# A change to a kernel

A Trainium2 kernel in raw Bass. Each change is traced through the code before it is run; then its result is given, and at the end why.

## The inputs

The reference program's inputs, by name, type and shape:

~~~text
x: float32 [4, 256, 128]
cond_1024: float32 [4, 128]
L0_cond_W_mod: float32 [128, 768]
L0_cond_b_mod: float32 [768]
L0_cond_W_qkv: float32 [128, 3072]
L0_cond_W_out: float32 [1024, 128]
L0_cond_b_out: float32 [128]
L0_cond_W1: float32 [128, 512]
L0_cond_b1: float32 [512]
L0_cond_W2: float32 [512, 128]
L0_cond_b2: float32 [128]
L1_cond_w_norm1: float32 [128]
L1_cond_t1_w1: float32 [128, 128]
L1_cond_t1_b1: float32 [128]
L1_cond_t1_w2: float32 [128, 256]
L1_cond_t1_b2: float32 [256]
L1_cond_w_norm2: float32 [128]
L1_cond_t2_w1: float32 [128, 128]
L1_cond_t2_b1: float32 [128]
L1_cond_t2_w2: float32 [128, 256]
L1_cond_t2_b2: float32 [256]
L1_cond_wq: float32 [128, 128]
L1_cond_bq: float32 [128]
L1_cond_wk: float32 [128, 128]
L1_cond_bk: float32 [128]
L1_cond_wv: float32 [128, 128]
L1_cond_bv: float32 [128]
L1_cond_wo: float32 [128, 128]
L1_cond_bo: float32 [128]
L1_cond_w_gate: float32 [128, 512]
L1_cond_w_up: float32 [128, 512]
L1_cond_w_down: float32 [512, 128]
L2_cond_wi: float32 [128, 128]
L2_cond_ni: float32 [128]
L2_cond_wf: float32 [128, 128]
L2_cond_nf: float32 [128]
L2_cond_wg: float32 [128, 128]
L2_cond_ng: float32 [128]
L2_cond_wo: float32 [128, 128]
L2_cond_no_: float32 [128]
L2_cond_gn: float32 [128]
L2_cond_wm1: float32 [1024, 128]
L2_cond_nm1: float32 [128]
L2_cond_wm2: float32 [128, 512]
L2_cond_nm2: float32 [512]
L2_cond_wa0: float32 [128, 128]
L2_cond_na0: float32 [128]
L2_cond_wa1: float32 [1152, 128]
L2_cond_na1: float32 [128]
L2_cond_wa2: float32 [128, 576]
L2_cond_na2: float32 [576]
L2_cond_wa3: float32 [768, 128]
L2_cond_ba3: float32 [768]
L2_cond_na3: float32 [128]
L2_cond_wr: float32 [768]
L2_cond_wa4: float32 [768, 768]
L2_cond_ba4: float32 [768]
L2_cond_na4: float32 [768]
L3_cond_norm_g: float32 [128]
L3_cond_norm_b: float32 [128]
L3_cond_Wq: float32 [128, 128]
L3_cond_bq: float32 [128]
L3_cond_Wk: float32 [128, 128]
L3_cond_bk: float32 [128]
L3_cond_Wv: float32 [128, 128]
L3_cond_bv: float32 [128]
L3_cond_emb_W: float32 [128, 256]
L3_cond_emb_b: float32 [256]
L3_cond_sn_g: float32 [128]
L3_cond_sn_b: float32 [128]
L3_cond_out_W: float32 [128, 128]
L3_cond_out_b: float32 [128]
~~~

## The kernel

This version passes the check below. Parts that the changes do not touch are left out, as marked.

~~~python
import concourse.bass as bass
import numpy as np
from concourse import mybir
from contextlib import ExitStack
F32 = mybir.dt.float32
BF16 = mybir.dt.bfloat16
F32R = mybir.dt.float32r
ALU = mybir.AluOpType
ACT = mybir.ActivationFunctionType
AX = mybir.AxisListType.X
P = 128
NB, SEQ = 4, 256
QT = SEQ // P
TT_ = NB * QT
TOK = NB * SEQ
H = 16
DH0, DH1 = 64, 8
INNER = H * DH0
# ... lines 19 to 30 left out
W1, W1N = columns([("t1w1", P), ("t1w2", 2 * P), ("t2w1", P), ("t2w2", 2 * P), ("qkv", 3 * P), ("wo", P),
                   ("gate", FF), ("up", FF), ("down", FF)])
W2, W2N = columns([("wa0", P), ("wa1", 2 * ADA), ("wa3", OUT6), ("wa4", 6 * OUT6), ("wi", P), ("wf", P),
                   ("wg", P), ("wo", P), ("wm1", 2 * FF), ("wm2", FF)])
# ... lines 35 to 42 left out
QUANT = [("wa0", P * P), ("wa1", 2 * ADA * P), ("wa2", ADA * P), ("wa3", OUT6 * P), ("wa4", OUT6 * OUT6),
         ("wi", P * P), ("wf", P * P), ("wg", P * P), ("wo", P * P), ("wm1", 2 * FF * P), ("wm2", FF * P)]
# ... lines 45 to 47 left out
SUMS += [("wi", 0, P), ("wf", 0, P), ("wg", 0, P), ("wo", 0, P), ("wm1", 0, 2 * FF), ("wm2", 0, FF)]
TABLES = [("cos", QT * 2 * DH1), ("sin", QT * 2 * DH1), ("ident", P), ("blocks", P),
          ("sel", NB * P), ("inv_n", 11), ("msel", 2 * P)]
def cond_seq_kernel(nc, x, w0, w1, w2, wa2, w3, col, row, adr, tab, out):
    ctx = ExitStack()
    with ctx:
        sems = {}
        def S(name):
            if name not in sems:
                sems[name] = ctx.enter_context(nc.semaphore(name))
            return sems[name]
        def sb(name, shape, dt=F32):
            return ctx.enter_context(nc.sbuf_tensor(name, shape, dt))
        w0s, w1s, w3s = sb("w0s", [P, W0N]), sb("w1s", [P, W1N]), sb("w3s", [P, W3N])
# ... lines 62 to 71 left out
        def part(t, at, name, a=0, b=None):
            s, e = at[name]
            return t[:, s + a:(e if b is None else s + b)]
# ... lines 75 to 78 left out
        xT = sb("xT", [P, TOK])
# ... lines 80 to 103 left out
        nmax = sb("nmax", [P, NB * H // 8, QT, 8])
        rrec = sb("rrec", [P, 2, H])
# ... lines 106 to 115 left out
        with ExitStack() as ctx_area:
            qaT = placed("qaT", [P, 4, TOK], F32R)
            kaT = placed("kaT", [P, 4, TOK], F32R)
            mT = placed("mT", [P, 2, SEQ], F32R)
            nmx = placed("nmx", [P, QT, P], F32R)
            msel = placed("msel", [P, 2 * P], F32R)
        LAYER1_END = 8 * TOK + 2 * SEQ + QT * P + 2 * P
        AREA = H * SEQ + 8 * SEQ + QT * INNER + 3 * QT * SEQ + 2 * QT * SEQ + QT * INNER + 8 * SEQ
# ... lines 124 to 126 left out
        qk, turned, vz, oT, a4row, a4use = views(area[:, LAYER1_END:], (2, 2 * P), (2 * P,), (TT_, VW), (4, SEQ), (OUT6,), (OUT6,))
        qT, kT, vs, pT = views(area[:, :], (2, 8 * SEQ), (2, 8 * SEQ), (2, QT * INNER), (4, QT * SEQ))
        prob, aT = views(big[:, :], (4, QT * SEQ), (8 * SEQ,))
# ... lines 130 to 149 left out
        pT1 += [tab_[:, 8 + i * 4:12 + i * 4, :].rearrange("p t d -> p (t d)") for i in range(2)]
        qka = big[:, 0:2048].rearrange("p (i t d) -> p i t d", i=2, t=QT)
        junk1, = views(areab[:, 2 * (LAYER1_END + 6 * P + TT_ * VW + 4 * SEQ):], (2, FF))
        aT1 = [xT[:, 0:512], xT[:, 512:1024]]
        A4_AT = (W2N + 6 * P) // 2
        a4 = [a4use[0:NB, :], a4row[0:NB, :], w0s[0:NB, A4_AT:A4_AT + 2 * ADA]]
        params = adrs[:, 0:OUT6]
        w2q = w0s[:, :].bitcast(BF16)[:, 0:W2N]
        wa2q = w0s[0:AC, :].bitcast(BF16)[:, W2N:W2N + 6 * P]
        bank = [ctx.enter_context(nc.psum_tensor(f"bank{i}", [P, 512], F32)) for i in range(8)]
        bankb = [b[:, :].bitcast(BF16) for b in bank]
        block = ctx.enter_context(nc.Block())
        def row_bc(r, n):
            return r.unsqueeze(1).to_broadcast([r.shape[0], n, r.shape[1]])
        def two(i):
            return bank[i][:, :].rearrange("p (t d) -> p t d", d=P)
        ADA_NAMES = ["wa0", "wa1", "wa2", "wa3", "wa4"]
        ADA_DEVIATIONS = {"wa0": P, "wa1": P, "wa2": ADA, "wa3": P, "wr": OUT6, "wa4": OUT6}
        DEVIATIONS = {"n1a": (1e-5, P), "n1b": (1e-5, P), "n2a": (1e-6, P), "h2": (1e-8, P), "oo": (1e-5, P),
                      "o2": (1e-8, P), "n2b": (1e-6, P), "m2": (1e-8, P), "hh": (1e-8, FF), "n3": (1e-5, P),
                      "n3y": (1e-5, P)}
        STATS = ["n2a", "n2b", "n3", "n3y"]
        SQUARED = [tag for tag in DEVIATIONS if tag not in STATS]
        NORMS = ["n0a", "n0b", "n1a", "n1b", "n3", "n3y"]
        WHOLE = [("wf", 0), ("wf", 1), ("wi", 0), ("wi", 1), ("wg", 0), ("wg", 1), ("wo", 0), ("wo", 1),
                 ("wm1", 0), ("wm1", 1)]
        PLACE = {"wi": 0, "wf": 1, "wg": 2, "wo": 0, "wm1": 0}
        def dev_index(tag):
            return list(DEVIATIONS).index(tag)
        def half_of(half):
            return range(4 * half, 4 * half + 4)
        def nth(tags, tag, half):
            return 2 * list(tags).index(tag) + half + 1
        ADA_SHAPE = {"wa0": (1, P, P), "wa1": (1, P, 2 * ADA), "wa2": (6, AC, P), "wa3": (1, P, OUT6),
                     "wa4": (6, P, OUT6)}
        def ada_weight(name, ch, lo, hi):
            if name == "wa2":
                return wa2q[:, ch * P + lo:ch * P + hi]
            width = {"wa0": P, "wa1": 2 * ADA, "wa3": OUT6, "wa4": OUT6}[name]
            return part(w2q, W2, name, ch * width + lo, ch * width + hi)
        def splits(width):
            return [(lo, min(lo + 384, width)) for lo in range(0, width, 384)]
        WEAVE = {"wa0": 0, "wa1": 11, "wa2": 27, "wa3": 38, "wr": 52, "wa4": 55}
        USE, TOP, WORTH, SCALE, CLIP, TURN, TAKE, PRODUCT, RESULT = 2, 3, 4, 5, 6, 7, 8, 9, 10
# ... lines 194 to 200 stand in the diff
        UNITS = 12
        UNIT_STEP = [(0, 1), (2, 3), (), (4, 5), (6, 7), (8, 9), (10,), (11,)]
        SUM_STEP = 9
        def unit_bank(i):
            return 4 + i % 4 if i < 8 else 7
        def unit_taken(i):
            b, j = i // UNITS, i % UNITS
            if j < 4:
                return "a0_qv", 8 * b + j + 1
            if j < 8:
                return "a0_k", 4 * b + j - 3
            return "a0_qv", 8 * b + j - 3
        def step_units(s):
            b, j = s // 8 + 1, s % 8
            if s < 8:
                return [8 + 2 * s, 9 + 2 * s]
            return [b * UNITS + u for u in UNIT_STEP[j]] if b < NB else []
        def ada_pieces(name):
            return sum(len(splits(ADA_SHAPE[n][2])) for n in ADA_NAMES[:ADA_NAMES.index(name)])
        def at_step(i, first, every, count):
            n = (i - first) // every
            return [n] if i >= first and (i - first) % every == 0 and n < count else []
        def octet(i, offset):
            return at_step(i, offset, 8, NH // 8)
        def quad(i, offset):
            return at_step(i, offset, 4, NH // 4)
        def out_tile(i, offset):
            return [2 * b + q for q in range(QT) for b in at_step(i, offset + q, H, NB)]
        QKV_STEP, ROPE_STEP, HIGH_STEP, LOW_STEP, PART_STEP = (1, 3), (2, 4), (7, 8), (8, 9), (9, 10, 11, 12)
        def of_batch(i, steps):
            b, j = i // H + 1, i % H
            return [len(steps) * b + n for n, at in enumerate(steps) if at == j and b < NB]
        def shared_uses():
            uses = [("qkv", t) for t in range(QT)] + [("part", n) for n in range(4)]
            for i in range(STEPS):
                uses += [("max", o) for o in octet(i, MAX_TURN)]
                uses += [("qkv", t) for t in of_batch(i, QKV_STEP)]
                uses += [("part", n) for n in of_batch(i, PART_STEP)]
                uses += [("out", n) for n in out_tile(i, OUT_TURN)]
                uses += [("att", 0)] if i == ATT_TURN else []
                uses += [("wo", 0)] if i == ATT_OUT else []
            return uses + [("att", 1), ("wo", 1)]
        SHARED = shared_uses()
        SHARED_TAKEN = {"qkv": "a1_qkv", "part": "a1_taken", "max": "a1_mTs", "out": "a1_norm", "att": "a1_aT",
                        "wo": "a1_add"}
        def shared_bank(kind, n):
            return 6 - SHARED.index((kind, n)) % 2
        def shared_taken(kind, n):
            use = SHARED.index((kind, n))
            return (SHARED_TAKEN[SHARED[use - 2][0]], SHARED[use - 2][1] + 1) if use >= 2 else ("xT", 2 * NB + 2)
        def parts_of(i, low, dt):
            t = qka[:, i].rearrange("p t (h r d) -> p (t h) r d", r=4, d=DH1)
            t = t[:, :, low::2, :] if i == 0 else t[:, :, 2 * low:2 * low + 2, :]
            return t.bitcast(dt) if dt is not F32 else t
        def head_rows(n):
            return slice(32 * (n % 4), 32 * (n % 4) + 32)
        SRC = {"wa0": part(adrs, ADR, "c"), "wa1": a4[2][:, 0:P], "wa2": a4[0][:, 0:ADA], "wa3": a4[2][:, 0:P],
               "wr": a4[0][:, 0:OUT6], "wa4": a4[2][:, 0:OUT6]}
        DST = {"wa0": a4[2], "wa1": a4[2], "wa2": a4[2], "wa3": a4[0], "wa4": params}
        def m1_bank(u):
            return u if u < 8 else (u - 6) % 8
        def part_place(n):
            b, i, c = n // 4, n // 2 % 2, n % 2
            return (qaT, kaT)[i][:, 2 * c:2 * c + 2, b * SEQ:(b + 1) * SEQ]
        def hi_of(i, dt=F32R):
            return parts_of(i, 0, dt)
        def lo_of(i):
            return parts_of(i, 1, F32R)
        def rope_of(i, b):
            return tab_[:, 4 * i + b % 2 * QT:4 * i + b % 2 * QT + QT, :].rearrange("p t (h d) -> p (t h) d", d=DH1)
        @block.sync
        def _(sp):
            sp.dma_start(cols[:, :], col).then_inc(S("col_in"), 16)
            sp.dma_start(xs[:, :, :], x.rearrange("(t p) d -> p t d", p=P)).then_inc(S("x_in"), 16)
# ... lines 275 to 281 left out
            sp.dma_start(w1s[:, :], w1).then_inc(S("w1_in"), 16)
# ... lines 283 to 292 left out
        def _(pool):
# ... lines 294 to 357 left out
            for name in ("wg", "wo", "wm1", "wm2"):
# ... lines 359 to 370 left out
        def _(act):
# ... lines 372 to 375 left out
            def modulated(tag, half, scale, bias, f=ACT.Identity):
                act.wait_ge(S("normed_T"), nth(NORMS, tag, half))
                for b in (2 * half, 2 * half + 1):
                    acti(xT[:, b * SEQ:(b + 1) * SEQ], bank[6 + half][:, (b % 2) * SEQ:(b % 2 + 1) * SEQ],
                         f, scale=scale(b), bias=bias(b)).then_inc(S("xT"), 1)
# ... lines 381 to 401 left out
            def exponents(n):
# ... lines 403 to 405 left out
                for q in range(QT):
                    e = acti(prob[:, n % 4, q, :], bank[n % 4][:, q * SEQ:(q + 1) * SEQ], ACT.Exp,
                             bias=nmax0[:, n % 4, q:q + 1], accum_out=rsum0[:, n % 4, q:q + 1])
                e.then_inc(S("a0_exp"), 1)
            def take_outputs0(p):
                act.wait_ge(S("a0_PV"), p + 1)
                acti(aT[:, p % 8, :], bank[6][:, 0:SEQ], ACT.Copy).then_inc(S("a0_aT"), 1)
# ... lines 413 to 451 left out
            act.wait_ge(S("x_ready"), 1)
# ... lines 453 to 455 left out
            act.wait_ge(S("x_ready"), 2)
            squares("n1a", 1, lambda t: xs[:, t, :], junk1)
            modulated("n1a", 1, lambda b: ada1[:, 0, b:b + 1], lambda b: ada1[:, 1, b:b + 1])
            def high_parts(m):
# ... lines 460 to 463 left out
                acti(hi_of(i), rope_of(i, b).unsqueeze(2).to_broadcast([P, QT * H, 2, DH1]), ACT.Copy
                     ).then_inc(S("a1_hi"), 1)
            def take_part(n):
                act.wait_ge(S("a1_part"), n + 1)
                acti(part_place(n), bank[shared_bank("part", n)][:, :].rearrange("p (g t) -> p g t", g=2), ACT.Copy
                     ).then_inc(S("a1_taken"), 1)
# ... lines 470 to 478 left out
            def ada_result(name, s):
                act.wait_ge(S("ada_worth"), ADA_NAMES.index(name) + 1)
                lo, hi = splits(ADA_SHAPE[name][2])[s]
                act.wait_ge(S("ada_mm"), ada_pieces(name) + s + 1)
                acti(DST[name][:, lo:hi], bank[7][0:NB, 0:hi - lo], ACT.Copy, scale=a4s[:, 5:6]
                     ).then_inc(S("ada_piece"), 1)
            def weave(i):
                if i == WEAVE["wa2"] - 1:
                    act.wait_ge(S("ada_piece"), ada_pieces("wa2"))
                    acti(a4[0][:, 0:ADA], a4[2][:, 0:ADA], ACT.Silu).then_inc(S("silu_row"), 1)
                for name in ADA_NAMES:
                    s = i - WEAVE[name]
                    if s == 0 and name == "wa0":
                        act.wait_ge(S("silu_row"), 1)
                        ada_square(name)
                    if s == 0 and name in ("wa1", "wa3"):
                        act.wait_ge(S("ada_piece"), ada_pieces(name))
                        ada_square(name)
                    if s == 0 and name in ("wa2", "wa4"):
                        act.wait_ge(S("ada_src"), {"wa2": 1, "wa4": 3}[name])
                        ada_square(name)
                    for p in at_step(s, RESULT, 2, len(splits(ADA_SHAPE[name][2]))):
                        ada_result(name, p)
                if i == WEAVE["wr"]:
                    act.wait_ge(S("ada_src"), 2)
                    ada_square("wr")
            def exponents1(n):
                act.wait_ge(S("a1_ST"), n + 1)
                if n >= 6:
                    act.wait_ge(S("a1_PV"), (n - 6) // 4 + 1)
                acti(pT1[n % 6], bank[2 + n % 2][:, :], ACT.Exp).then_inc(S("a1_exp"), 1)
            def take_max(o):
                act.wait_ge(S("a1_mT"), o + 1)
                acti(mT[:, o % 2, :], bank[shared_bank("max", o)][:, 0:SEQ], ACT.Copy).then_inc(S("a1_mTs"), 1)
            def take_values(g):
                act.wait_ge(S("a1_PV"), g + 1)
                if g >= 4:
                    act.wait_ge(S("a1_oT"), QT * (g // 4))
                acti(oT[:, g % 4, :], bank[4][:, 0:SEQ], ACT.Copy).then_inc(S("a1_o"), 1)
            def take_outputs(half):
                act.wait_ge(S("a1_aTmm"), half + 1)
                acti(aT1[half], bank[shared_bank("att", half)][:, :], ACT.Copy).then_inc(S("a1_aT"), 1)
            def norm1b(half):
# ... lines 522 to 531 stand in the diff
                    high_parts(m)
                for n in of_batch(i - 1, PART_STEP):
                    take_part(n)
                if i == ATT_TAKE:
                    take_outputs(0)
                weave(i)
            def take_par(pieces):
                for k in pieces:
                    act.wait_ge(S("par_mm"), k + 1)
                    acti(par[:, k // 2, k % 2 * 384:(k % 2 + 1) * 384], bank[2 + k % 3][:, 0:384], ACT.Copy
                         ).then_inc(S("par"), 1)
            norm1b(0)
            take_outputs(1)
            take_par(range(3))
            modulated("n1b", 0, lambda b: ada1[:, 2, b:b + 1], lambda b: ada1[:, 3, b:b + 1])
            norm1b(1)
            take_par(range(3, 8))
            for u in range(8):
                act.wait_ge(S("m1_mm"), 2 * u + 1)
                j, half = u % 4, u // 4
                acti(big[:, j * TOK + half * 512:j * TOK + half * 512 + 512], bank[m1_bank(2 * u)][:, :],
                     ACT.Gelu).then_inc(S("m1_g"), 1)
                if u == 0:
                    modulated("n1b", 1, lambda b: ada1[:, 2, b:b + 1], lambda b: ada1[:, 3, b:b + 1])
            def turned(k):
                name, half = WHOLE[k]
                act.wait_ge(S("whole_T"), k + 1)
                acti(qiT[:, PLACE[name], half * 512:half * 512 + 512], bankb[6 + k % 2][:, 0:512],
                     ACT.Copy).then_inc(S("whole_Ts"), 1)
            def product(n, dst, f):
                name, half = WHOLE[n]
                act.wait_ge(S("h2_mm"), n + 1)
                for t in half_of(half):
                    m = acti(dst[:, t, :], two(n)[:, t % 4, :], f, scale=am2[:, half, PLACE[name], t % 4:t % 4 + 1])
                m.then_inc(S("h2_act"), 1)
            for half in range(2):
                act.wait_ge(S("l2_ready"), half + 1)
                squares("h2", half, lambda t: xn[:, t, :], junk)
            for k in (1, 3, 5):
                name, half = WHOLE[k]
                act.wait_ge(S("l2_scale"), half + 1)
                for t in range(4):
                    o = u3[:, half, PLACE[name], t, :]
# ... lines 575 to 639 left out
            for b in range(NB):
                act.wait_ge(S("l3_kmax"), b // 2 + 1)
                acti(fT[:, b * SEQ:(b + 1) * SEQ], fT[:, b * SEQ:(b + 1) * SEQ], ACT.Exp, bias=km[:, b:b + 1],
# ... lines 643 to 652 left out
            for half in range(2):
                act.wait_ge(S("l3_qT"), half + 1)
                acti(xT[:, half * 512:half * 512 + 512], bank[3 + half][:, :], ACT.Copy).then_inc(S("l3_q"), 1)
# ... lines 656 to 660 left out
        def _(pe):
            mm = nc.tensor.matmul
# ... lines 663 to 665 left out
            for j in range(6):
                m = mm(bank[0][:, 4 * j:4 * j + 4], part(w0s, W0, "mod", j * P, (j + 1) * P), silu_c[:, :],
# ... lines 668 to 670 left out
            for b in range(NB):
                for g in range(2):
                    o = (b % 2) * 2 * P + g * P
                    m = mm(bank[1 + b // 2][:, o:o + P], silu_rep[:, b, :],
# ... lines 675 to 685 left out
            def unit(i):
                b, j = i // UNITS, i % UNITS
                if i < 8:
                    pe.wait_ge(S("xT"), (1, 1, 2, 4)[i % 4])
                else:
                    pe.wait_ge(S("xT"), b + 1)
# ... lines 692 to 695 left out
                to, rhs = bank[unit_bank(i)], xT[:, b * SEQ:(b + 1) * SEQ]
                if j < 8:
                    pe.wait_ge(S("wq0_in" if j < 4 else "wk0_in"), 16)
                    for cc in range(2):
                        at = (j // 4) * INNER + (2 * (j % 4) + cc) * P
                        m = mm(to[:, cc * SEQ:(cc + 1) * SEQ], part(w0s, W0, "qkv", at, at + P), rhs,
                               start=True, stop=True)
                else:
                    pe.wait_ge(S("wv0_in"), 16)
                    u = j - 8
                    m = mm(to[:, :], xT[:, b * SEQ + u // 2 * P:b * SEQ + (u // 2 + 1) * P],
# ... lines 707 to 709 left out
            def pair_scores(p):
# ... lines 711 to 715 left out
                for q in range(QT):
                    for a in range(2):
                        r = slice(a * DH0, (a + 1) * DH0)
                        m = mm(bank[(2 * p + a) % 4][:, q * SEQ:(q + 1) * SEQ], qT[r, b % 2, c, q * P:(q + 1) * P],
# ... lines 720 to 722 left out
            def turn0(n):
# ... lines 724 to 728 left out
                for k in range(QT):
                    for q in range(QT):
                        m = nc.tensor.transpose(bank[4 + n % 2][:, k * SEQ + q * P:k * SEQ + (q + 1) * P],
                                                prob[:, n % 4, q, k * P:(k + 1) * P], ident)
                m.then_inc(S("a0_T"), 1)
            def pair_values(p):
# ... lines 735 to 739 left out
                for k in range(QT):
                    for a in range(2):
                        n = 2 * p + a
                        m = mm(bank[6][a * DH0:(a + 1) * DH0, 0:SEQ], vs[:, b % 2, k, (2 * c + a) * DH0:(2 * c + a + 1) * DH0],
                               pT[:, n % 4, k, :], start=(k == 0), stop=(k == QT - 1))
                m.then_inc(S("a0_PV"), 1)
            def result(b):
# ... lines 747 to 752 left out
                for q in range(QT):
                    for c in range(8):
                        m = mm(bank[7][:, q * P:(q + 1) * P], aT[:, c, q * P:(q + 1) * P],
# ... lines 756 to 778 left out
            for n, (name, lo, hi) in enumerate(SUMS):
                j = QI[name]
                m = mm(bank[5][:, j:j + 1], ones[:, :], wsum[:, n:n + 1], start=(lo == 0),
# ... lines 782 to 784 left out
            for i in range(2):
                m = mm(bank[3][:, 4 * i:4 * i + 4], part(w1s, W1, ("t1w1", "t2w1")[i]), part(cols, COL, "c"),
# ... lines 787 to 789 left out
            for i in range(2):
                for half in range(2):
                    m = mm(bank[4][:, 8 * i + 4 * half:8 * i + 4 * half + 4],
                           part(w1s, W1, ("t1w2", "t2w2")[i], half * P, (half + 1) * P), hid1[:, i, :],
                           start=True, stop=True)
            pe.wait_ge(S("w3_in"), 16)
            for half in range(2):
                m = mm(bank[4][:, 16 + 4 * half:20 + 4 * half], part(w3s, W3, "emb", half * P, (half + 1) * P),
                       silu_c[:, :], start=True, stop=True)
            m.then_inc(S("cond_mm"), 1)
            pe.wait_ge(S("a0_y"), NB)
            normed_T("n0b", 0)
            normed_T("n0b", 1)
            def down_half(tag, w, at, name, half, to, ready):
                pe.wait_ge(S(ready[0]), ready[1])
                for t in half_of(half):
                    for j in range(4):
                        m = mm(two(to)[:, t % 4, :], big[:, j * TOK + t * P:j * TOK + (t + 1) * P],
                               part(w, at, name, j * P, (j + 1) * P), start=(j == 0), stop=(j == 3))
                m.then_inc(S(tag), 1)
            for u in range(8):
                j, half = u % 4, u // 4
                pe.wait_ge(S("xT"), NB + (4 if u >= 4 else 2))
                if u == 4:
                    pe.wait_ge(S("ada_cols"), 1)
                m = mm(bank[u][:, :], part(w0s, W0, "w1", j * P, (j + 1) * P), xT[:, half * 512:half * 512 + 512],
                       start=True, stop=True)
                m.then_inc(S("m0_hmm"), 1)
                if u == 5:
                    down_half("m0_ymm", w0s, W0, "w2", 0, 0, ("m0_h", 4))
            down_half("m0_ymm", w0s, W0, "w2", 1, 1, ("m0_h", 8))
            normed_T("n1a", 0)
            def to_shared(kind, n):
                sem, count = shared_taken(kind, n)
                pe.wait_ge(S(sem), count)
                return bank[shared_bank(kind, n)]
            def qkv1(t):
                pe.wait_ge(S("xT"), 2 * NB + t // QT + 1)
                to = to_shared("qkv", t)
                mm(to[:, 0:3 * P], xT[:, t * P:(t + 1) * P], part(w1s, W1, "qkv"), start=True, stop=True
                   ).then_inc(S("a1_qkvmm"), 1)
            def turn_part(n):
                b, i, c = n // 4, n // 2 % 2, n % 2
                pe.wait_ge(S("a1_lo"), 2 * b + i + 1)
                to = to_shared("part", n)
                for g in range(2):
                    for t in range(QT):
# ... lines 837 to 871 stand in the diff
                    pe.wait_ge(S("a1_o"), g)
                for k in range(QT):
                    for n in range(4 * g, 4 * g + 4):
                        at = n % H * (DH1 + 1)
                        m = mm(bank[4][head_rows(n), 0:SEQ], vz[:, n // H * QT + k, at:at + 32],
                               pT1[n % 6][:, k * SEQ:(k + 1) * SEQ], start=(k == 0), stop=(k == QT - 1))
                m.then_inc(S("a1_PV"), 1)
            def turn_values(n):
                b, q = n // QT, n % QT
                pe.wait_ge(S("a1_o"), 4 * b + 4)
                to = to_shared("out", n)
                for g in range(4):
                    m = nc.tensor.transpose(to[:, g * P:(g + 1) * P], oT[:, g, q * P:(q + 1) * P], ident)
                m.then_inc(S("a1_oT"), 1)
            pe.wait_ge(S("msel"), 1)
# ... lines 887 to 892 stand in the diff
            pe.wait_ge(S("xT"), 3 * NB)
            def ada_turn(name):
                n, r = ADA_SHAPE[name][0:2]
                pe.wait_ge(S("ada_row"), 3 * ADA_NAMES.index(name) + 3)
                for ch in range(n):
                    m = nc.tensor.transpose(bank[7][0:r, 384 + ch * 4:384 + ch * 4 + 4], a4[1][:, ch * r:(ch + 1) * r],
                                            ident[0:NB, 0:NB])
                m.then_inc(S("ada_qT"), 1)
            def ada_product(name, s):
                n, r, width = ADA_SHAPE[name]
                pe.wait_ge(S("ada_qTs"), ADA_NAMES.index(name) + 1)
                pe.wait_ge(S("wq"), QI[name] + 1)
                lo, hi = splits(width)[s]
                if s >= 1:
                    pe.wait_ge(S("ada_piece"), ada_pieces(name) + s)
                for ch in range(n):
                    m = mm(bank[7][0:NB, 0:hi - lo], a4T[0:r, ch, :], ada_weight(name, ch, lo, hi),
                           start=(ch == 0), stop=(ch == n - 1))
                m.then_inc(S("ada_mm"), 1)
            def weave(i):
                for name in ADA_NAMES:
                    s = i - WEAVE[name]
                    if s == TURN:
                        ada_turn(name)
                    for p in at_step(s, PRODUCT, 2, len(splits(ADA_SHAPE[name][2]))):
                        ada_product(name, p)
            def turn_outputs(half):
                pe.wait_ge(S("a1_norm"), 4 * half + 4)
                to = to_shared("att", half)
                for t in half_of(half):
                    m = nc.tensor.transpose(to[:, (t % 4) * P:(t % 4 + 1) * P], att1[:, t, :], ident)
                m.then_inc(S("a1_aTmm"), 1)
            def outputs(half):
                pe.wait_ge(S("a1_aT"), half + 1)
                to = to_shared("wo", half)
                for t in half_of(half):
                    m = mm(to[:, (t % 4) * P:(t % 4 + 1) * P], aT1[half][:, (t % 4) * P:(t % 4 + 1) * P],
                           part(w1s, W1, "wo"), start=True, stop=True)
                m.then_inc(S("a1_ymm"), 1)
# ... lines 932 to 941 stand in the diff
                    turn_part(n)
                for g in quad(i, VALUES):
                    values1(g)
                for n in out_tile(i, OUT_TURN):
                    turn_values(n)
                if i == ATT_TURN:
                    turn_outputs(0)
                if i == ATT_OUT:
                    outputs(0)
                weave(i)
            def par_products(pieces):
                for k in pieces:
                    if k >= 3:
                        pe.wait_ge(S("par"), k - 2)
                    b, s = k // 2, k % 2
                    mm(bank[2 + k % 3][:, 0:384], part(tabs, TAB, "sel", b * P, (b + 1) * P)[0:NB, :],
                       params[:, s * 384:(s + 1) * 384], start=True, stop=True).then_inc(S("par_mm"), 1)
            turn_outputs(1)
            pe.wait_ge(S("par_rows"), 1)
            par_products(range(3))
            outputs(1)
            normed_T("n1b", 0)
            par_products(range(3, 6))
            for u in range(16):
                half, j, up = u // 8, (u % 8) // 2, u % 2
                if u in (0, 8):
                    pe.wait_ge(S("xT"), 3 * NB + 2 * half + 2)
                if u == 2:
                    par_products(range(6, 8))
                    normed_T("n1b", 1)
                    pe.wait_ge(S("par"), 8)
                if u == 5:
                    pe.wait_ge(S("x_ready"), 4)
                if u == 6:
                    pe.wait_ge(S("xT"), 4 * NB)
                if 8 <= u < 14:
                    pe.wait_ge(S("m1_u"), (u - 8) // 2 + 2)
                if u == 14:
                    pe.wait_ge(S("x_ready"), 5)
                m = mm(bank[m1_bank(u)][:, :], part(w1s, W1, "up" if up else "gate", j * P, (j + 1) * P),
                       xT[:, half * 512:half * 512 + 512], start=True, stop=True)
                m.then_inc(S("m1_mm"), 1)
                if u == 9:
                    down_half("m1_ymm", w1s, W1, "down", 0, 0, ("m1_u", 4))
            down_half("m1_ymm", w1s, W1, "down", 1, 2, ("m1_u", 8))
# ... lines 987 to 995 left out
            def whole_product(k, to):
                name, half = WHOLE[k]
                pe.wait_ge(S("whole_Ts"), k + 1)
                for t in half_of(half):
                    m = mm(two(to)[:, t % 4, :], qiT[:, PLACE[name], t * P:(t + 1) * P], part(w2q, W2, name),
# ... lines 1001 to 1003 left out
            def half_T(done, src, half, to):
                for t in half_of(half):
                    m = nc.tensor.transpose(two(to)[:, t % 4, :], src(t), ident)
# ... lines 1007 to 1019 left out
            for half in range(2):
# ... lines 1021 to 1023 left out
                half_T("h2_oT", lambda t: xT[:, t * P:(t + 1) * P], half, 6 + half)
# ... lines 1025 to 1027 left out
            def hidden_product(t):
# ... lines 1029 to 1032 left out
                for s in range(2):
                    m = mm(bank[2 * (t % 2) + 2 + s][:, :], qiT[:, 0, t * P:(t + 1) * P],
# ... lines 1035 to 1040 left out
            for t in range(TT_ + 1):
# ... lines 1042 to 1049 left out
                if t >= 1:
                    r = t - 1
                    pe.wait_ge(S("m2_hqTs"), r + 1)
                    for c in range(4):
                        m = mm(two(6 + r // 4)[:, r % 4, :], hqT[:, r % 2, c, :], part(w2q, W2, "wm2", c * P, (c + 1) * P),
                               start=(c == 0), stop=(c == 3))
                    m.then_inc(S("m2_ymm"), 1)
            pe.wait_ge(S("x_ready"), 10)
            for half in range(2):
                normed_T("n3", half)
            for half in range(2):
                pe.wait_ge(S("xT"), 4 * NB + 2 * half + 2)
                mm(bank[half][:, :], part(w3s, W3, "qkv", 2 * P, 3 * P), xT[:, half * 512:half * 512 + 512],
                   start=True, stop=True).then_inc(S("l3_kmm"), 1)
            for t in range(TT_):
                mm(bank[2 + t // 2][:, (t % 2) * 2 * P:(t % 2 + 1) * 2 * P], xT[:, t * P:(t + 1) * P],
# ... lines 1066 to 1069 left out
            def contexts(half):
                pe.wait_ge(S("l3_kt"), half + 1)
                pe.wait_ge(S("l3_v"), half + 1)
                for b in (2 * half, 2 * half + 1):
                    for k in range(QT):
                        m = mm(two(2 + 3 * half)[:, b, :], tb[:, b * QT + k, :], big[:, (b * QT + k) * P:(b * QT + k + 1) * P],
                               start=(k == 0), stop=(k == QT - 1))
                m.then_inc(S("l3_ctxmm"), 1)
            def by_contexts(half):
                pe.wait_ge(S("l3_q"), half + 1)
                pe.wait_ge(S("l3_ctx"), 2 * half + 2)
                for t in half_of(half):
                    m = mm(two(half)[:, t % 4, :], xT[:, t * P:(t + 1) * P], ctx3[:, t // QT, :], start=True, stop=True)
# ... lines 1083 to 1091 left out
            for t in range(TT_):
                pe.wait_ge(S("xT"), 5 * NB + t // QT + 1)
                m = mm(two(t // 4)[:, t % 4, :], xT[:, t * P:(t + 1) * P], part(w3s, W3, "out"),
# ... lines 1095 to 1098 left out
        def _(dve):
# ... lines 1100 to 1181 left out
            def residual(half, src, at, j, ready, n):
# ... lines 1183 to 1188 left out
                tt(xs[:, h4, :], xs[:, h4, :], ta[:, h4, :], ALU.add).then_inc(S("x_ready"), 1)
# ... lines 1190 to 1307 left out
            def mlp_out(half):
# ... lines 1309 to 1314 left out
                tt(xs[:, h4, :], xs[:, h4, :], ta[:, h4, :], ALU.add).then_inc(S("x_ready"), 1)
# ... lines 1316 to 1318 left out
            def table(t, name, lo, hi):
                return part(tabs, TAB, name, t % QT * 2 * DH1, (t % QT + 1) * 2 * DH1)\
                    .rearrange("p (i d) -> p i d", i=2)[:, :, lo:hi].unsqueeze(2).to_broadcast([P, 2, H, hi - lo])
# ... lines 1322 to 1325 left out
            def take_qkv(t):
                dve.wait_ge(S("a1_qkvmm"), t + 1)
                src = bank[shared_bank("qkv", t)]
                tt(vz[:, t, 0:H * (DH1 + 1)].rearrange("p (h c) -> p h c", c=DH1 + 1)[:, :, 0:DH1],
# ... lines 1330 to 1343 left out
            def low_parts(m):
                b, i = m // 2, m % 2
                dve.wait_ge(S("a1_hi"), m + 1)
                tt(lo_of(i), rope_of(i, b).unsqueeze(2).to_broadcast([P, QT * H, 2, DH1]), hi_of(i, F32), ALU.subtract
                   ).then_inc(S("a1_lo"), 1)
            def top1(n):
                dve.wait_ge(S("a1_S"), n + 1)
                V.tensor_reduce(nmax[:, n // 8, :, n % 8], bank[n % 2][:, :].rearrange("p (q k) -> p q k", q=QT), AX,
                                ALU.max, negate=True).then_inc(S("a1_max"), 1)
# ... lines 1353 to 1360 left out
            def normalise1(n):
# ... lines 1362 to 1366 left out
                tt(att1[:, n, :].rearrange("p (h d) -> p h d", d=DH1), o[:, :, 0:DH1],
                   rrec[:, n % 2, :].unsqueeze(2).to_broadcast([P, H, DH1])).then_inc(S("a1_norm"), 1)
            dve.wait_ge(S("vz_ones"), 1)
            V.tensor_copy(msel[:, :], part(tabs, TAB, "msel")).then_inc(S("msel"), 1)
# ... lines 1371 to 1392 left out
                        if name == "wa2":
                            dve.wait_ge(S("ada_src"), 1)
                        dve.wait_ge(S("ada_rstd"), list(ADA_DEVIATIONS).index(name) + 1)
                        V.scalar_tensor_tensor(row, SRC[name], a4s[:, 2:3], part(adrs, ADR, "na" + name[2]),
                                               ALU.mult, ALU.mult).then_inc(S("ada_row"), 1)
                    if s == TOP:
                        dve.wait_ge(S("ada_row"), 3 * n + 1)
                        V.tensor_reduce(a4s[:, 3:4], row, AX, ALU.max, apply_absolute_value=True
                                        ).then_inc(S("ada_top"), 1)
                    if s == WORTH:
                        dve.wait_ge(S("ada_top"), n + 1)
                        row_factors(name)
                    if s == SCALE:
                        dve.wait_ge(S("ada_worth"), n + 1)
                        ts(row, row, a4s[:, 4:5], MAGIC, ALU.mult, ALU.add).then_inc(S("ada_row"), 1)
                    if s == CLIP:
                        dve.wait_ge(S("ada_row"), 3 * n + 2)
                        ts(row, row, MAGIC + 127.0, MAGIC - 128.0, ALU.min, ALU.max).then_inc(S("ada_row"), 1)
                    if s == TAKE:
                        dve.wait_ge(S("ada_qT"), n + 1)
                        ts(a4T[0:r, 0:chs, :], bank[7][0:r, 384:384 + 4 * chs].rearrange("p (c b) -> p c b", b=NB), MAGIC, None,
                           ALU.subtract).then_inc(S("ada_qTs"), 1)
                    if s == RESULT + 3 and name == "wa3":
                        dve.wait_ge(S("ada_piece"), ada_pieces("wa4"))
                        tt(SRC["wr"], SRC["wr"], part(adrs, ADR, "ba3"), ALU.add).then_inc(S("ada_src"), 1)
                    if s == RESULT + 3 and name == "wa4":
                        dve.wait_ge(S("ada_piece"), ada_pieces("wa4") + 2)
                        link(tt(params, params, part(adrs, ADR, "ba4"), ALU.add))
                        for j in (1, 4):
                            m = ts(params[:, j * P:(j + 1) * P], params[:, j * P:(j + 1) * P], 1.0, None, ALU.add)
                        m.then_inc(S("par_rows"), 1)
                if i == WEAVE["wr"] + USE:
                    dve.wait_ge(S("ada_rstd"), 5)
                    V.scalar_tensor_tensor(SRC["wa4"], SRC["wr"], a4s[:, 2:3], part(adrs, ADR, "wr"), ALU.mult,
                                           ALU.mult).then_inc(S("ada_src"), 1)
                    dve.wait_ge(S("ada_src"), 3)
            def attention_out(half):
                dve.wait_ge(S("a1_ymm"), half + 1)
                h4 = slice(4 * half, 4 * half + 4)
                tt(xn[:, h4, :], two(shared_bank("wo", half)), row_bc(part(rows, ROW, "bo1"), 4), ALU.add
                   ).then_inc(S("a1_add"), 1)
                dve.wait_ge(S("a1_add"), half + 1)
                tt(xs[:, h4, :], xs[:, h4, :], xn[:, h4, :], ALU.add).then_inc(S("x_ready"), 1)
# ... lines 1436 to 1443 stand in the diff
                    rope(t)
                for m in of_batch(i, LOW_STEP):
                    low_parts(m)
                for n in out_tile(i, OUT_TAKE):
                    normalise1(n)
                if i == ATT_ADD:
                    attention_out(0)
                weave(i)
            dve.wait_ge(S("x_ready"), 3)
            rms_norm("n1b", 0)
            attention_out(1)
            dve.wait_ge(S("x_ready"), 4)
            rms_norm("n1b", 1)
            def gated_hidden(u):
                dve.wait_ge(S("m1_mm"), 2 * u + 2)
                dve.wait_ge(S("m1_g"), u + 1)
                j, half = u % 4, u // 4
                o = big[:, j * TOK + half * 512:j * TOK + half * 512 + 512]
                tt(o, o, bank[m1_bank(2 * u + 1)][:, :]).then_inc(S("m1_u"), 1)
            def mlp_out1(half):
                dve.wait_ge(S("m1_ymm"), half + 1)
                h4 = slice(4 * half, 4 * half + 4)
                tt(xs[:, h4, :], xs[:, h4, :], two(2 * half), ALU.add).then_inc(S("x_ready"), 1)
                dve.wait_ge(S("x_ready"), 5 + half)
            for u in range(5):
                gated_hidden(u)
            mlp_out1(0)
            stats(0)
            gated_hidden(5)
            dve.wait_ge(S("par"), 2 * NB)
            step = centred("n2a", 0, 1)
            shifted("n2a", 0, 0, step)
            gated_hidden(6)
            gated_hidden(7)
            steps = [largest(1, 0, ("wi", "wf", "wg"), ("ni", "nf", "ng"))]
            mlp_out1(1)
            stats(1)
            shifted("n2a", 1, 0, centred("n2a", 1, 1))
            steps.append(largest(2, 1, ("wi", "wf", "wg"), ("ni", "nf", "ng")))
            for half in range(2):
                worths("h2", half, 0, 3, "wi", steps[half])
            dve.wait_ge(S("l2_scale"), 2)
            for k in (0, 2, 4):
# ... lines 1487 to 1497 left out
            for half in range(2):
# ... lines 1499 to 1504 left out
                for b in (2 * half, 2 * half + 1):
                    V.tensor_tensor_scan(xT[:, b * SEQ:(b + 1) * SEQ], fT[:, b * SEQ:(b + 1) * SEQ],
                                         bank[2 + half][:, (b % 2) * SEQ:(b % 2 + 1) * SEQ], 0.0,
# ... lines 1508 to 1510 left out
            for half in range(2):
# ... lines 1512 to 1517 left out
                steps.append(largest(3 + half, half, ("wo",), ("no",)))
# ... lines 1519 to 1522 left out
            for half in range(2):
                worths("o2", half, 0, 1, "wo", steps[half])
# ... lines 1525 to 1527 left out
            for half in range(2):
                residual(half, two(half), 0, 2, "h2_mm", 7 + half)
                dve.wait_ge(S("x_ready"), 7 + half)
# ... lines 1531 to 1571 left out
            for half in range(2):
                residual(half, two(6 + half), 1, 5, "m2_ymm", 4 * half + 4)
                dve.wait_ge(S("x_ready"), 9 + half)
# ... lines 1575 to 1591 left out
            def heads_of(half):
                return slice(half * 4 * H, (half + 1) * 4 * H)
            def by_head(v):
                return v.unsqueeze(2).to_broadcast([P, 4 * H, DH1])
# ... lines 1596 to 1630 left out
def shape_tables():
    at, n = columns(TABLES)
    t = np.zeros((P, n), np.float32)
    pos = np.arange(SEQ, dtype=np.float32)
# ... lines 1635 to 1647 left out
    msel = np.zeros((P, 2, P), np.float32)
    for h in range(8):
        at_row = 32 * (h % 4) + 2 * h
        msel[at_row:at_row + 2, h // 4, :] = 1.0
    t[:, slice(*at["msel"])] = msel.reshape(P, 2 * P)
# ... lines 1653 to 1658 left out
def kernel(**inputs):
# ... lines 1660 to 1665 left out
    w0 = np.concatenate([L(0, "W_mod"), L(0, "W_qkv"), chunks(L(0, "W_out")), L(0, "W1"), chunks(L(0, "W2"))], 1)
    w1 = np.concatenate([L(1, "t1_w1"), L(1, "t1_w2"), L(1, "t2_w1"), L(1, "t2_w2"), L(1, "wq"), L(1, "wk"),
                         L(1, "wv"), L(1, "wo"), L(1, "w_gate"), L(1, "w_up"), chunks(L(1, "w_down"))], 1)
    w2 = np.concatenate([L(2, "wa0").T, L(2, "wa1").T, L(2, "wa3").T, chunks(L(2, "wa4").T), L(2, "wi").T,
                         L(2, "wf").T, L(2, "wg").T, L(2, "wo").T, L(2, "wm1").T, chunks(L(2, "wm2").T)], 1)
# ... lines 1671 to 1692 left out
    return r.results[0]["out"].reshape(NB, SEQ, P)
~~~

## The check

Each version is built for the chip and then run in the instruction-level simulator with its race detector on. The run must end, and the outputs must be finite and agree with the reference within bounds. A version can fail by a data race, a semaphore race, a deadlock, NaN or inf, wrong values, a read of memory that it has not written, or a refusal by the build. The simulator fills memory that was never written with NaN and refuses most reads of bytes that still belong to an earlier tile.

## Change 1, to the kernel above

~~~diff
--- before.py
+++ after.py
@@ -194,7 +194,7 @@
         NH = NB * H
         LAG = 14
         STEPS = NH + 22
-        MAX_PARTS, MAX_TURN, MAX_TAKE = 8, 9, 10
+        MAX_PARTS, MAX_TURN, MAX_TAKE = 8, 10, 10
         VALUES, VALUES_TAKE, OUT_TURN, OUT_TAKE = LAG + 5, LAG + 6, LAG + 19, LAG + 20
         ATT_TURN, ATT_TAKE, ATT_OUT, ATT_ADD = 52, 53, 54, 56
         PAIRS = NB * H // 2
@@ -522,10 +522,11 @@
                 act.wait_ge(S("x_ready"), 3 + half)
                 squares("n1b", half, lambda t: xs[:, t, :], junk1)
             for i in range(STEPS):
+                for n in (i - LAG, i + 1 - LAG):
+                    if i % 2 == 0 and 0 <= n < NH:
+                        exponents1(n)
                 for o in octet(i, MAX_TAKE):
                     take_max(o)
-                if 0 <= i - LAG < NH:
-                    exponents1(i - LAG)
                 for g in quad(i, VALUES_TAKE):
                     take_values(g)
                 for m in of_batch(i, HIGH_STEP):
@@ -837,35 +838,50 @@
                         m = nc.tensor.transpose(to[:, g * SEQ + t * P:g * SEQ + (t + 1) * P],
                                                 qka[:, i, t, (2 * c + g) * P:(2 * c + g + 1) * P], ident)
                 m.then_inc(S("a1_part"), 1)
-            def scores1(n):
-                b, g, r = n // H, n % H // 4, head_rows(n)
-                pe.wait_ge(S("a1_taken"), 4 * b + 4)
+            def score_ready(n):
+                pe.wait_ge(S("a1_taken"), 4 * (n // H) + 4)
                 if n < 2:
                     pe.wait_ge(S("x_ready"), 2)
                 else:
                     pe.wait_ge(S("a1_max"), n - 1)
-                for q in range(QT):
-                    m = mm(bank[n % 2][:, q * SEQ:(q + 1) * SEQ], qaT[r, g, b * SEQ + q * P:b * SEQ + (q + 1) * P],
-                           kaT[r, g, b * SEQ:(b + 1) * SEQ], start=True, stop=True)
-                m.then_inc(S("a1_S"), 1)
+            def score(n, q):
+                b, g, r = n // H, n % H // 4, head_rows(n)
+                m = mm(bank[n % 2][:, q * SEQ:(q + 1) * SEQ], qaT[r, g, b * SEQ + q * P:b * SEQ + (q + 1) * P],
+                       kaT[r, g, b * SEQ:(b + 1) * SEQ], start=True, stop=True)
+                if q == QT - 1:
+                    m.then_inc(S("a1_S"), 1)
             def turn_max(o):
                 pe.wait_ge(S("a1_nm"), o + 1)
                 to = to_shared("max", o)
                 for q in range(QT):
                     m = nc.tensor.transpose(to[:, q * P:(q + 1) * P], nmx[:, q, :].bitcast(F32), ident)
                 m.then_inc(S("a1_mT"), 1)
-            def scores_less_max(n):
-                b, g, r = n // H, n % H // 4, head_rows(n)
+            def turned_score_ready(n):
                 pe.wait_ge(S("a1_mTs"), n // 8 + 1)
                 if n >= 2:
                     pe.wait_ge(S("a1_exp"), n - 1)
+            def turned_score(n, k):
+                b, g, r = n // H, n % H // 4, head_rows(n)
+                mm(bank[2 + n % 2][:, k * SEQ:(k + 1) * SEQ], kaT[r, g, b * SEQ + k * P:b * SEQ + (k + 1) * P],
+                   qaT[r, g, b * SEQ:(b + 1) * SEQ], start=True, stop=False)
+            def less_max(n, k):
+                g, r = n % H // 4, head_rows(n)
+                m = mm(bank[2 + n % 2][:, k * SEQ:(k + 1) * SEQ], msel[r, g % 2 * P:(g % 2 + 1) * P],
+                       mT[r, n // 8 % 2, :], start=False, stop=True)
+                if k == QT - 1:
+                    m.then_inc(S("a1_ST"), 1)
+            def burst(heads_, late):
+                for n in heads_:
+                    score_ready(n)
+                for n in late:
+                    turned_score_ready(n)
                 for k in range(QT):
-                    to = bank[2 + n % 2][:, k * SEQ:(k + 1) * SEQ]
-                    mm(to, kaT[r, g, b * SEQ + k * P:b * SEQ + (k + 1) * P], qaT[r, g, b * SEQ:(b + 1) * SEQ],
-                       start=True, stop=False)
-                    m = mm(to, msel[r, g % 2 * P:(g % 2 + 1) * P],
-                           mT[r, n // 8 % 2, :], start=False, stop=True)
-                m.then_inc(S("a1_ST"), 1)
+                    for n in heads_:
+                        score(n, k)
+                    for n in late:
+                        turned_score(n, k)
+                    for n in late:
+                        less_max(n, k)
             def values1(g):
                 pe.wait_ge(S("a1_exp"), 4 * g + 4)
                 if g >= 1:
@@ -887,6 +903,9 @@
             for t in range(QT):
                 qkv1(t)
             normed_T("n1a", 1)
+            pe.wait_ge(S("x_ready"), 2)
+            for u in range(4):
+                mm(bank[u % 2][:, :], part(w1s, W1, "wo"), xT[:, 0:512], start=True, stop=True)
             for n in range(4):
                 turn_part(n)
             pe.wait_ge(S("wscale"), 1)
@@ -932,10 +951,8 @@
             for i in range(STEPS):
                 for o in octet(i, MAX_TURN):
                     turn_max(o)
-                if i < NH:
-                    scores1(i)
-                if 0 <= i - LAG < NH:
-                    scores_less_max(i - LAG)
+                if i % 2 == 0:
+                    burst([n for n in (i, i + 1) if n < NH], [n for n in (i - LAG, i + 1 - LAG) if 0 <= n < NH])
                 for t in of_batch(i, QKV_STEP):
                     qkv1(t)
                 for n in of_batch(i, PART_STEP):
@@ -1436,8 +1453,9 @@
             for i in range(STEPS):
                 for o in octet(i, MAX_PARTS):
                     max_parts(o)
-                if i < NH:
-                    top1(i)
+                for n in (i, i + 1):
+                    if i % 2 == 0 and n < NH:
+                        top1(n)
                 for t in of_batch(i - 1, QKV_STEP):
                     take_qkv(t)
                 for t in of_batch(i - 1, ROPE_STEP):
~~~

### Trace

1. The hunks, in order.
 - `MAX_TURN` 9 -> 10. This moves PE's `turn_max` and the "max" entries in `shared_uses()`, so the bank parity and predecessors of the shared banks 5/6 change.
 - ACT loop: `exponents1` runs in pairs on even steps, now before `take_max`. It touches banks 2/3, `pT1`, `a1_ST`, `a1_PV`, `a1_exp`.
 - PE helpers are split into `score`, `turned_score`, `less_max` and `burst`, on banks 0 to 3 with `qaT`, `kaT`, `msel`, `mT`.
 - Four extra matmuls into banks 0/1 reading `xT[:, 0:512]` and `wo`.
 - PE loop: `burst` on even steps after `turn_max`.
 - DVE loop: `top1(i)`, `top1(i+1)` on even steps, after `max_parts` and before `take_qkv`.

2. Extra matmuls. Do banks 0/1 still hold something unread? They held the layer-0 MLP output. `pe.wait_ge(S("x_ready"), 2)` is the same wait that used to guard the first scores, and it stands before them now. Is `xT[:, 0:512]` written? `qkv1(0)` and `qkv1(1)` go through `to_shared`, whose first uses wait `("xT", 2 * NB + 2)`, that is batches 0 and 1 of n1a. `modulated("n1a", 1)` writes the other half. The operands match those of `outputs`. The results are overwritten by a `start=True` score. Nothing is wrong here.

3. Accumulation inside `burst`. Does an interleaved start clear a partial sum? Take i=14: heads 14, 15 and late 0, 1. For k=0 the order is bank 0, bank 1, bank 2 start, bank 3 start, bank 2 add, bank 3 add. Each bank's add follows its own start before k=1 starts in that bank. The Trainium skill's PSUM page says that `first_mm` clears bits over one bank's quadrants and leaves data alone, so the finished k=0 columns survive. Row tiles: heads 14, 15, 0, 1 sit on row groups 2, 3, 0, 1 and in four different banks, so no two row tiles share a bank in a burst. `a1_ST` fires at k=1 on the last `less_max` of each head.

4. Slot reuse of scores. Burst(2,3) waits `a1_max` >= 1 and >= 2, and DVE's step 0 gives both. Late (2,3) at i=16 waits `a1_exp` >= 1 and 2, which ACT's step 14 gives. At i=62 the last score pair waits `a1_max` >= 62, met by step 60. The last late pair (62,63) is at i=76, within STEPS=86.

5. `pT1` and values. exponents1(6),(7) at ACT step 20 need `a1_PV` >= 1, from values1(0) at PE step 19, which itself needs `a1_exp` >= 4 from steps 14 and 16. exponents1(10) at step 24 needs PV 2, from PE step 23, which needs `a1_exp` 8 from step 20. No cycle there.

6. Max path. max_parts(0) at DVE step 8 precedes turn_max(0) at PE step 10. take_max(0) at ACT step 10 precedes late head 0 at 14, and take_max(1) at 18 precedes head 8 at 22. At 18, ACT waits for `a1_ST` 6 before take_max(1); the burst of step 18 asks only `a1_mTs` >= 1, so it can run.

7. Does the reordered shared list keep every `to_shared` wait reachable? The list with index:
 - 0, 1 qkv0, 1; 2 to 5 part0..3
 - 6 qkv2 (i=1), 7 qkv3 (i=3), 8 part4 (9), 9 max0 (10), 10 part5 (10), 11 part6, 12 part7
 - 13 qkv4 (17), 14 max1 (18), 15 qkv5 (19), 16 part8 (25), 17 max2 (26), 18 part9, 19 part10, 20 part11
 - 21 qkv6 (33), 22 out0 (33), 23 max3 (34), 24 out1 (34)

 PE emits max, qkv, part, out within a step, which agrees with the list.

8. First trips. max0 (index 9) waits on 7, qkv3: `a1_qkv` 4, from DVE step 4. part5 (10) waits on part4: `a1_taken` 5, from ACT step 10 after take_max(0), whose transpose PE has already issued. max1 (14) waits on 12, part7, taken at ACT step 13. max2 (17) waits on 15, qkv5, taken at DVE step 20. All of these are reachable.

9. Step 34. max3 (23) waits on 21, qkv6: `a1_qkv` >= 7. `take_qkv(6)` runs on DVE where `of_batch(i - 1, QKV_STEP)` has i-1 = 33, so in DVE step 34. In that step DVE first runs, since 34 is even, `top1(34)` and `top1(35)`, and `top1(34)` has `dve.wait_ge(S("a1_S"), n + 1)`, which needs 35.

10. Who raises `a1_S` to 35? `score(34, 1)`, issued by `burst([34, 35], ...)` in PE step 34. PE step 34 begins with `for o in octet(i, MAX_TURN): turn_max(o)`, and `at_step(34, 10, 8, 8)` gives o = 3. So PE stands in `to_shared("max", 3)` waiting for `a1_qkv` >= 7, while DVE stands in `top1(34)` waiting for `a1_S` >= 35. The burst of step 32 issued only heads 32 and 33, so `a1_S` is 34.

11. Can another increment break the cycle? The rest of `take_qkv` is left out, but `shared_taken` counts `a1_qkv` as one per tile, and tile 6 is taken only by DVE's step-34 call. The `take_qkv` line stands after the `top1` lines. With MAX_TURN at 9, max3 fell at i=33 ahead of qkv6 in the list, so it did not depend on qkv6. The move to 10 creates the dependency. ACT at step 34 waits for `a1_ST` of heads 20 and 21, also from the blocked burst, so it cannot help.

12. Anything earlier? Steps 0 to 33 show no missing wait: bank, `pT1`, `mT` and score reuse all keep their semaphore. `nmx` is rewritten by max_parts(1) at step 16, after turn_max(0); its guarding wait is in lines left out.

13. Weighing. The circular wait between PE and DVE at step 34 holds on every schedule, because both queues wait in program order. No certain fault precedes it. The forecast is a hang: PE on `a1_qkv`, DVE on `a1_S`.

Verdict before the run: it deadlocks (chance of passing: 3 in 100).

### Result

The version deadlocked.

~~~text
DeadlockException: Deadlock detected!
simulate(): machine quiescent with 27 timeline(s) still parked — deadlock:
  core 0 I-149: parked on SemWait { wait: SyncWait { sync_type: semaphore, id: 127, ant_name: Some("ada_square"), wait_mode: sem_ge_imm, wait_value: Some(4), wait_reg: None }, receive_overhead_ns: 35 }
  core 0 I-3094: parked on SemWait { wait: SyncWait { sync_type: semaphore, id: 219, ant_name: Some("a1_qkv"), wait_mode: sem_ge_imm, wait_value: Some(7), wait_reg: None }, receive_overhead_ns: 29 }
[cut]
~~~

## Trying a fix

Steps 9 to 11 found it: the wait for `a1_qkv` 7 is PE's, in `turn_max(3)`; DVE stands in `top1(34)`. The wait for `ada_square` 4 is likely a follower. The repair runs `take_qkv` before `top1`; `MAX_TURN` 9 alone would block `out0` on `take_max(3)`, behind `exponents1`.

~~~diff
--- before.py
+++ after.py
@@ -1454,9 +1454,9 @@
                 for o in octet(i, MAX_PARTS):
                     max_parts(o)
+                for t in of_batch(i - 1, QKV_STEP):
+                    take_qkv(t)
                 for n in (i, i + 1):
                     if i % 2 == 0 and n < NH:
                         top1(n)
-                for t in of_batch(i - 1, QKV_STEP):
-                    take_qkv(t)
                 for t in of_batch(i - 1, ROPE_STEP):
                     rope(t)
~~~

`take_qkv(6)` needs only `qkv1(6)` of PE step 33, so `a1_qkv` reaches 7 before `top1(34)` waits, and PE goes on to burst(34, 35). Later shared uses were recounted: max4 waits for qkv7 of DVE step 36, out1 for `normalise1(0)` behind a burst already issued, max5 for part15; none closes a cycle. The left-out body of `take_qkv` could lean on a wait of `top1`, but its `a1_qkvmm` wait covers all earlier PE work. Chance of passing: 88 in 100.

The patched version passed the check.

The pass confirms that taking the qkv tile before the `top1` pair ends the circular wait. The program order on DVE really changes, so the fault is cured; all hunks of change 1 stay. What is given up is the place of the `top1` pair ahead of `take_qkv` in steps 2, 4, 18, 20, 34 and 36.

"needs only `qkv1(6)`" and the follower reading guessed at left-out lines. `MAX_TURN` 9 with `take_max` ahead of `exponents1` would also break the cycle by recount, but was not run. No run tested a hunk alone, and the patched version was not run on a chip.

## Why change 1 failed

The deciding rule comes from the code: each queue passes its waits in program order, so a release queued behind a wait that the blocked engine must feed never comes. Before the change, max3 stood at step 33 ahead of qkv6 and waited on part10, which asks nothing of DVE's step 34. A chip would hang too, since the debugging page of the Trainium skill names unsatisfiable semaphore waits as a cause of hangs.

The trace in hindsight. The forecast was right. Steps 9 and 10 decided it, resting on the list of step 7, whose indices 21 and 23 recount correctly.

Step 2 is false in "The operands match those of `outputs`". There `wo` is the moving operand and the `xT` slice the stationary one; in the added matmuls `wo` is stationary and `xT[:, 0:512]` moves.

Step 11 assumed one `a1_qkv` per tile with the rest of `take_qkv` left out; the parked wait for 7 agrees. Step 12 left the guard on `nmx` open because its lines are left out. The patched version keeps `MAX_PARTS` and `MAX_TURN` at 8 and 10 and passed with the race detector on, so that order held in the run.

To carry over. When a step constant moves an entry in a shared-bank rotation, rebuild the list and, for each entry, check that the release two uses back is not queued, directly or through another engine, behind a wait fed by what the waiting engine issues only later.
